# A change to a kernel

A Trainium2 kernel in raw Bass. Each change is traced through the code before it is run; then its result is given, and at the end why.

## The inputs

From the reference program:

~~~python
kernel_name = 'mk_flamingo_gated_d2_seqx_r4_1c288c'
~~~

The reference program's inputs, by name, type and shape:

~~~text
x: float32 [2, 512, 256]
ctx_768: float32 [2, 1024, 192]
mask_BxS2_bk0: bool [2, 1024]
g_xattn: float32 [2]
g_ffn: float32 [2]
L0_xattn_ln_x_g: float32 [192]
L0_xattn_ln_x_b: float32 [192]
L0_xattn_ln_l_g: float32 [256]
L0_xattn_ln_l_b: float32 [256]
L0_xattn_qn_g: float32 [64]
L0_xattn_kn_g: float32 [64]
L0_xattn_Wq: float32 [256, 256]
L0_xattn_Wkv: float32 [512, 192]
L0_xattn_Wlkv: float32 [512, 256]
L0_xattn_Wo: float32 [256, 256]
L0_xattn_bo: float32 [256]
L0_ffn_k0: bool [512, 1024]
L0_ffn_k1: bool [1024, 1024]
L0_ffn_k2: bool [1024, 256]
L0_ffn_s0: float32 []
L0_ffn_s1: float32 []
L0_ffn_s2: float32 []
L1_xattn_Wq: float32 [256, 1024]
L1_xattn_Wk: float32 [192, 1024]
L1_xattn_Wv: float32 [192, 1024]
L1_xattn_Wo: float32 [1024, 256]
L1_xattn_bo: float32 [256]
L1_ffn_gate_w: float32 [16, 256]
L1_ffn_gate_bias: float32 [16]
L1_ffn_w1: float32 [16, 192, 256]
L1_ffn_w2: float32 [16, 256, 192]
L1_ffn_w3: float32 [16, 192, 256]
L1_ffn_ws1: float32 [192, 256]
L1_ffn_ws2: float32 [256, 192]
L1_ffn_ws3: float32 [192, 256]
~~~

## The kernel

This version passes the check below. Parts that the changes do not touch are left out, as marked.

~~~python
from contextlib import ExitStack
import concourse.bass as bass
from concourse import mybir
from concourse.alu_op_type import AluOpType as ALU
F32 = mybir.dt.float32
F32R = mybir.dt.float32r
U8 = mybir.dt.uint8
U32 = mybir.dt.uint32
ACT = mybir.ActivationFunctionType
AX = mybir.AxisListType
P = 128
NB, S, D = 2, 512, 256
KT = D // P
TT = S // P
NCTX, DC = 1024, 192
DC1 = DC - P
CT = NCTX // P
DH = 64
# ... lines 19 to 22 left out
UNITS = 16
BLOCKS = UNITS // 2
# ... lines 25 to 28 left out
LN_EPS = 1e-5
SCALE = DH ** -0.5
BIG = 3.0e38
PROJ_BANKS = [0, 1, 3, 4, 0, 1, 3, 4, 2, 5, 3, 4, 2, 5]
# ... lines 33 to 38 stand in the diff
W1 = {"q": 0, "k": 512, "v": 1024, "wo": 1536}
W1_COLS = 2048
WE_COLS = 768
CHUNK = 1024
R_LN, R_W, R_XC = 0, 4096, 10240
R_AT = 2048
# ... lines 45 to 47 left out
CONST = ["ln_x_g0", "ln_x_g1", "ln_x_b0", "ln_x_b1", "ln_l_g0", "ln_l_g1", "ln_l_b0", "ln_l_b1",
# ... lines 49 to 55 left out
def program(nc, stack, x_d, ctx_d, ctxT_d, mask_d, cst_d, bo_d, gbias_d, w0_d, k0_d, k1_d, k2_d, w1_d,
            gw_d, we_d, eye_d, ones_d, iota_d, out_d, comb_d):
    def sb(name, shape, dt=F32):
        return stack.enter_context(nc.sbuf_tensor(name, shape, dt))
# ... lines 60 to 66 stand in the diff
    half_ones = sb("half_ones", [P, 2])
    tg = sb("tg", [P, 8])
    bo = sb("bo", [P, D])
    st6 = sb("st6", [P, 8, 6])
    mv = sb("mv", [P, 8, 2])
    rstd = sb("rstd", [P, 16])
    nmax = sb("nmax", [P, 8])
    sums = sb("sums", [P, 32])
    rr = sb("rr", [P, 128])
# ... lines 76 to 90 stand in the diff
            self.layer = layer
            nk = NK0 if layer == 0 else NK1
            self.nk, self.kt, self.ng, self.nb = nk, nk // P, nk // 512, nk // 512
            at = R_ATT0 if layer == 0 else R_ATT1
            def take(cols):
                nonlocal at
                at += cols
                return R[:, at - cols:at]
            self.q = take(HG * 512).rearrange("p (j n) -> p j n", j=HG)
            self.k = take(HG * nk).rearrange("p (j n) -> p j n", j=HG)
            self.q_lo = (take(1024) if layer == 1 else R[:, R_LN:R_LN + 1024]).rearrange("p (j n) -> p j n", j=2)
# ... lines 102 to 111 stand in the diff
            self.score = [PS[:, 3 * r:3 * r + self.nb, :].rearrange("p b n -> p (b n)") for r in range(2)]
        def turn(self, u, g_):
            if g_ == 0:
# ... lines 115 to 122 stand in the diff
    h1 = [R[:, 18432 + 8192 * j:18432 + 8192 * (j + 1)].rearrange("p (k n) -> p k n", k=MT) for j in range(2)]
    fw0 = R[:, 34816:36864].rearrange("p (k n) -> p k n", k=KT)
# ... lines 125 to 128 left out
    k0b = FA[:, 2560:3584].bitcast(U8).rearrange("p (k n) -> p k n", k=4)
# ... lines 130 to 138 left out
    gst = wst[:, 1536:1568]
    names = (
# ... lines 141 to 147 stand in the diff
        "gw_split gate_done gate_sig rt_comb rt_turned rt_copied e_split_in e_split_out g_done u_done e_comb e_silu e_full e_hi e_lo e_y "
        "out_ready dve_step act_step pool_step pool_free").split()
    s = {n: sem(n) for n in names}
    def first(eng, name, value):
        if not isinstance(value, int) or value > 0:
            eng.wait_ge(s[name], value)
    class Steps:
        def __init__(self, eng, name):
            self.eng, self.sem, self.base, self.n = eng, s[name], 0, 0
# ... lines 157 to 159 left out
        def wait(self):
            self.eng.wait_ge(self.sem, self.base + self.n)
    mm = nc.tensor.matmul
    eye_ap = eye[:, :]
# ... lines 164 to 175 left out
    def wpair(layer, name, kt, width, a, b, rows=P):
        lo, hi = wcol(layer, name, kt, width, a, b)
        return WH[0:rows, lo:hi], WL[0:rows, lo:hi]
    def context_passes(layer, name, width, a, b, xc, c, z, weights_first):
        w0, w1 = wpair(layer, name, 0, width, a, b), wpair(layer, name, 1, width, a, b)
        x0 = tuple(xc[j][:, 0, c:z] for j in range(2))
# ... lines 182 to 188 stand in the diff
        sp.sem_inc(s["f3_done"], AHEAD_F3)
        sp.sem_inc(s["e_y"], AHEAD_Y)
        sp.sem_inc(s["g_done"], AHEAD_G)
        sp.dma_start(x[:, 0:TT, :], x_d[0].rearrange("(t p) n -> p t n", p=P)).then_inc(s["x_in0"], 16)
        sp.dma_start(cst[:, 0:NC_], cst_d).then_inc(s["cst_in"], 16)
        sp.dma_start(eye[:, :], eye_d).then_inc(s["cst_in"], 16)
# ... lines 195 to 202 stand in the diff
        sp.dma_start(x[:, TT:2 * TT, :], x_d[1].rearrange("(t p) n -> p t n", p=P)).then_inc(s["x_in1"], 16)
# ... lines 204 to 221 stand in the diff
            kt, h = c // 2, c % 2
            for to in ((0,) if kt == 0 else (0, DC1)):
# ... lines 224 to 226 left out
        def ffn_load(m):
            sp.dma_start(k12b[:, m % 2, 0:FF], k1_d[m]).then_inc(s[f"k1_in{m % 2}"], 16)
            sp.dma_start(k12b[:, m % 2, FF:FF + D], k2_d[m]).then_inc(s[f"k1_in{m % 2}"], 16)
# ... lines 230 to 272 left out
    def _(pool):
        step = Steps(pool, "pool_step")
# ... lines 275 to 281 left out
        def copy_queries(L, C, count):
            name = "qk0_hi" if L.layer == 0 else "pj_hi"
            pool.wait_ge(s[name], count)
            for slot in range(HG):
                rows, other = halves[slot % 2]
                pool.sem_inc(s["pool_free"], 1)
                g.tensor_scalar(L.q[other, slot, :], L.q[rows, slot, :].bitcast(F32), 1.0, 0.0, ALU.mult,
# ... lines 289 to 295 stand in the diff
            last = split(WH[:, c * CHUNK:(c + 1) * CHUNK], WL[:, c * CHUNK:(c + 1) * CHUNK], src)
            if c == W0["kv"] // CHUNK + 1:
                step(last)
                step.wait()
                last = stack_low(W0["kv"] + 512, 512)
            last.then_inc(s["w0_split"], 1)
            if c == W0["kv"] // CHUNK + 1:
                pool.wait_ge(s["w0_split"], c + 1)
        for b in range(NB):
            pool.wait_ge(s["ln_xn"], 2 * b + 1)
            pool.wait_ge(s["bo_gated"], 1)
# ... lines 307 to 309 left out
            pool.wait_ge(s["cx_hi"], 4 * b + 4)
            pool.wait_ge(s["bo_added"], b + 1)
            g.tensor_scalar(XC0[0][DC1:P, 1, :], XC0[0][0:DC1, 1, :].bitcast(F32), 1.0, 0.0, ALU.mult,
# ... lines 313 to 320 stand in the diff
                pool.wait_ge(s["f3_done"], AHEAD_F3 + 2 * m - 2)
            step(g.tensor_scalar(fw1[:, m % 2].rearrange("p k n -> p (k n)"), k12b[:, m % 2, 0:FF], 2.0, -1.0, ALU.mult, ALU.add))
            step.wait()
            g.tensor_scalar(fw2[:, m % 2], k12b[:, m % 2, FF:FF + D], 2.0, -1.0, ALU.mult, ALU.add).then_inc(s["fw1_ready"], 1)
            if m == 1:
                for c in range(4):
                    kt, h = c // 2, c % 2
                    pool.wait_ge(s[f"ctxT_in{h}"], 16 if kt == 0 else 48)
                    cols = slice(1024 * h, 1024 * h + 1024)
                    split(XC1[0][:, kt, cols], XC1[1][:, kt, cols], FB[:, cols]).then_inc(s["xc_lo"], 1)
# ... lines 331 to 374 left out
        with pool.Fori(0, ET // 2) as i:
            for r in range(2):
# ... lines 377 to 379 left out
                g.tensor_scalar(ew[r][0][:, 0:512], est[:, r, 0:512], 1.0, 0.0, ALU.mult, ALU.add).then_inc(s["pool_step"], 1)
                pool.wait_ge(s["pool_step"], base + 4 * i + 2 * r + 1)
                g.tensor_tensor(ew[r][1][:, 0:512], est[:, r, 0:512], ew[r][0][:, 0:512].bitcast(F32),
                                ALU.subtract).then_inc(s["e_split_in"], 1)
                pool.wait_ge(s["e_y"], AHEAD_Y + 4 * i + 2 * r - 2)
                pool.sem_inc(s["pool_free"], 1)
                g.tensor_scalar(ew[r][0][:, 512:768], est[:, r, 512:768], 1.0, 0.0, ALU.mult, ALU.add).then_inc(s["pool_step"], 1)
                pool.wait_ge(s["pool_step"], base + 4 * i + 2 * r + 2)
                g.tensor_tensor(ew[r][1][:, 512:768], est[:, r, 512:768], ew[r][0][:, 512:768].bitcast(F32),
# ... lines 389 to 399 stand in the diff
            G0 = L.ng * UNITS * C if L.layer == 0 else 32 * C + 32
# ... lines 401 to 404 left out
            elif L.layer == 0 and u >= 2:
                pe.wait_ge(s["p_lo"], G0 + L.ng * (u - 2) + n + 1)
# ... lines 407 to 412 left out
        def attention(L, b, C, filler=None):
# ... lines 414 to 461 left out
        def out_rows(C):
            pe.wait_ge(s["rspread"], 2 * C + 2)
            for p in range(2):
                for qt in range(TT):
# ... lines 466 to 493 stand in the diff
            pe.wait_ge(s["w0_split"], 3)
            def square_sums(i):
                pe.wait_ge(s["qk0_sq"], 8 * b + i + 1)
# ... lines 497 to 500 left out
                last.then_inc(s["qk0_ss"], 1)
            lat = [(LNH0[:, kt, :], LNL0[:, kt, :]) for kt in range(KT)]
            for i in range(8):
                if i >= 4:
                    pe.wait_ge(s["qk0_sq"], 8 * b + i - 3)
                if i < 2:
                    passes = three([(wpair(0, "q", kt, 256, i * P, i * P + P), lat[kt]) for kt in range(KT)])
                else:
# ... lines 509 to 511 left out
                    else:
                        passes = three([(wpair(0, "lkv", kt, 512, p * P, p * P + P), lat[kt]) for kt in range(KT)])
                group(PS[:, i % 4, :], passes).then_inc(s["qk0_done"], 1)
# ... lines 515 to 521 stand in the diff
                    passes = context_passes(0, "kv", 512, 256, 512, XC0, t * P, t * P + P, False)
                else:
                    c = (t - CT) * P
# ... lines 525 to 530 stand in the diff
                pe.wait_ge(s["qk0_spread"], 8 * b + i + 1)
                for tt in range(TT):
# ... lines 533 to 549 stand in the diff
                pe.wait_ge(s["f_act"], j - 3)
            passes = [(fw0[:, kt, m * P:m * P + P], X[:, kt, h * 512:h * 512 + 512])
                      for kt in range(KT) for X in (LNH, LNL)]
# ... lines 553 to 559 stand in the diff
                pe.wait_ge(s["fw1_ready"], m + 1)
# ... lines 561 to 598 left out
        def heads(g_, more):
            for b in range(NB):
# ... lines 601 to 603 left out
                def next_projections(u):
# ... lines 605 to 608 left out
                    pe.wait_ge(s["expd"], UNITS * C + u)
# ... lines 610 to 614 left out
                if nxt:
                    project(1 - b, J1, range(6, 8))
                    first_scores(C + 1, J1, 0)
                    pe.wait_ge(s["at_norm"], 2 * C + 2)
# ... lines 619 to 625 stand in the diff
            if u == 0:
# ... lines 627 to 647 left out
        pe.wait_ge(s["x_att"], 4 + 4 * NG1)
        for b in range(NB):
            ln_turn(4 * NB + b + 1, LN_BANKS[b])
            pe.wait_ge(s["ln_lo"], 6 * NB + 2 * (b + 1))
        pe.wait_ge(s["gw_split"], 1)
        for t in range(NB * TT):
            c = t * P
            passes = three([((LNH[:, kt, c:c + P], LNL[:, kt, c:c + P]), (gw[0][:, kt, :], gw[1][:, kt, :]))
                            for kt in range(KT)])
# ... lines 657 to 663 stand in the diff
                                       eye_ap)
        last.then_inc(s["rt_turned"], 1)
        pe.wait_ge(s["rt_copied"], 2)
        def gate_up(j, tile, r, h):
# ... lines 668 to 670 left out
            for part in (1, 0):
                c = part * 256
                pairs = [((ew[r][0][:, c + kt * P:c + kt * P + P], ew[r][1][:, c + kt * P:c + kt * P + P]),
# ... lines 674 to 699 left out
    def _(act):
        a_ = nc.scalar.activation
        col = {n: cst[:, i:i + 1] for i, n in enumerate(CONST)}
        def ln_root(n, cols=TT):
            act.wait_ge(s["ln_var"], n)
            a_(rstd[:, 8:8 + cols], rstd[:, 0:cols], ACT.Sqrt).then_inc(s["ln_std"], 1)
        def ln_split(n, b, dst):
            act.wait_ge(s["ln_turned"], n)
            for kt in range(KT):
                a_(dst[:, kt, b * S:b * S + S], PS[:, LN_BANKS[b][kt], :], ACT.Copy).then_inc(s["ln_hi"], 1)
# ... lines 710 to 719 left out
        def attention(L, b, C, filler=None):
# ... lines 721 to 729 left out
            for u in range(UNITS + 3):
                if u >= 4 and u % 2 == 0:
                    out_copy(u // 2 - 2)
                if u < UNITS:
                    for g_ in range(L.ng):
                        G = G0 + L.ng * u + g_
                        act.wait_ge(s["turned"], G + 1)
                        if g_ == 0:
                            first(act, "pv_done", K0 + u // 2 - 1)
                        a_(L.pt[0][:, (u // 2) % 2, 4 * g_:4 * g_ + 4, (u % 2) * P:(u % 2) * P + P],
                           L.turn(u, g_).rearrange("p (t n) -> p t n", t=4), ACT.Copy).then_inc(s["p_hi"], 1)
                if u + 1 < UNITS:
# ... lines 742 to 798 stand in the diff
            a_(hf[:, j % 2, :], PS[:, j % 4, :], ACT.Relu, scale=tg[:, 4:5]).then_inc(s["f_act"], 1)
        with act.Fori(0, MT // 2) as i:
            for c in range(4):
                act.wait_ge(s["f2_done"], 4 * i + c + 1)
                act.wait_ge(s["f_lo"], 2 * MT + 4 * i + c - 1)
                a_(hf[:, c % 2, :], PS[:, c, :], ACT.Relu, scale=tg[:, 5:6]).then_inc(s["f_act"], 1)
        def project_hi(J0, jobs, order=range(14), banks=PROJ_BANKS):
            for n in jobs:
                j = order[n]
                act.wait_ge(s["pj_done"], J0 + n + 1)
                src = PS[:, banks[n], :]
# ... lines 810 to 819 left out
        def heads(g_, more):
            for b in range(NB):
# ... lines 822 to 824 left out
                def next_projections(u):
                    project_hi(J1, {UNITS: range(2), UNITS + 1: range(2, 4)}.get(u, ()))
                attention(L1, b, C, next_projections if nxt else None)
# ... lines 828 to 834 stand in the diff
        ln_root(3 * NB + 1)
# ... lines 836 to 849 left out
        with act.Fori(0, ET // 2) as i:
            for c in range(4):
                act.wait_ge(s["g_done"], AHEAD_G + 4 * i + c + 1)
                a_(silu[:, c % 2, :], PS[:, 2 * (c % 2), :], ACT.Silu).then_inc(s["e_silu"], 1)
                act.wait_ge(s["e_full"], 4 * i + c + 1)
                act.wait_ge(s["e_y"], AHEAD_Y + 4 * i + c - 1)
                a_(eh[:, c % 2, 0, :], hful[:, c % 2, :], ACT.Copy).then_inc(s["e_hi"], 1)
    @block.vector
    def _(dve):
        step = Steps(dve, "dve_step")
# ... lines 860 to 881 stand in the diff
            for kt in range(KT):
                dve.wait_ge(s["ln_hi"], 2 * (n - 1) + kt + 1)
                cols = slice(b * S, b * S + S)
                inc(v.tensor_tensor(LNL[:, kt, cols], PS[:, LN_BANKS[b][kt], :], LNH[:, kt, cols].bitcast(F32), ALU.subtract), "ln_lo")
# ... lines 886 to 897 left out
        def attention(L, b, C, filler=None):
            U0, K0 = UNITS * C, BLOCKS * C
            G0 = L.ng * UNITS * C if L.layer == 0 else 32 * C + 32
            def split(u):
                for g_ in range(L.ng):
                    dve.wait_ge(s["p_hi"], G0 + L.ng * u + g_ + 1)
                    hi, lo = (L.pt[j][:, (u // 2) % 2, 4 * g_:4 * g_ + 4, (u % 2) * P:(u % 2) * P + P] for j in range(2))
                    turned = L.turn(u, g_).rearrange("p (t n) -> p t n", t=4)
                    inc(v.tensor_tensor(lo, turned, hi.bitcast(F32), ALU.subtract), "p_lo")
# ... lines 907 to 914 left out
            def spread_sums():
# ... lines 916 to 919 left out
                for p in range(2):
                    for qh in range(2):
                        src = rr[:, 8 * p + 4 * qh:8 * p + 4 * qh + 4].rearrange("p (h q) -> p q h", h=2)
                        dst = FA[:, 512 * p + 256 * qh:512 * p + 256 * qh + 256].rearrange("p (q h c) -> p q h c", q=2, h=2)
# ... lines 924 to 938 left out
        def out_norm(L, C):
            dve.wait_ge(s["o_sum"], BLOCKS * C + BLOCKS)
# ... lines 941 to 950 stand in the diff
                dve.wait_ge(s["wo_done"], 2 * C + w + 1)
                xt = x[:, b * TT + 2 * w:b * TT + 2 * w + 2, :].rearrange("p t n -> p (t n)")
                inc(v.scalar_tensor_tensor(xt, PS[:, 6 + w, :], tg[:, L.layer:L.layer + 1], xt, ALU.mult, ALU.add), "x_att")
# ... lines 954 to 957 left out
        step(v.tensor_scalar(tg[:, 5:6], cst[:, s0 + 1:s0 + 2], 2.0, None, ALU.mult))
# ... lines 959 to 1016 stand in the diff
                c = 1792 + 512 * (i % 2)
# ... lines 1018 to 1023 stand in the diff
                if i < 8:
                    dve.wait_ge(s["qk0_rb"], 8 * b + i + 1)
                    gain = tg[:, 7:8] if i < 2 else cst[:, q_ + 1:q_ + 2]
                    raw = FA[:, 512 * i:512 * i + 512]
# ... lines 1028 to 1052 stand in the diff
            dve.wait_ge(s["f_hi"], j + 1)
# ... lines 1054 to 1059 stand in the diff
                dve.wait_ge(s["f3_done"], AHEAD_F3 + 4 * i + c - 1)
                ffn_split(2 * MT + 4 * i + c, c % 2, fh2[:, c % 2, 0, :], fh2[:, c % 2, 1, :])
        def x_update(gate, name, banks=range(4)):
# ... lines 1063 to 1068 left out
        def project_lo(J0, jobs, order=range(14), banks=PROJ_BANKS):
            for n in jobs:
                j = order[n]
                dve.wait_ge(s["pj_hi"], J0 + n + 1)
                src = PS[:, banks[n], :]
                if j < 6:
                    for h, (rows, other) in enumerate(halves):
# ... lines 1076 to 1078 left out
                        else:
                            p, cols = (j - 2) // 2, slice((j - 2) % 2 * 512, (j - 2) % 2 * 512 + 512)
# ... lines 1081 to 1086 left out
        def heads(g_, more):
            for b in range(NB):
# ... lines 1089 to 1096 left out
                out_norm(L1, C)
                if nxt:
# ... lines 1099 to 1105 stand in the diff
        dve.wait_ge(s["bo_in"], 32)
        inc(v.tensor_scalar(bo[:, :], bo[:, :], tg[:, 1:2], None, ALU.mult), "bo_gated")
# ... lines 1108 to 1112 left out
        dve.wait_ge(s["ln_turned"], 2 * NB)
# ... lines 1114 to 1271 left out
~~~

## The check

Each version is built for the chip and then run in the instruction-level simulator with its race detector on. The run must end, and the outputs must be finite and agree with the reference within bounds. A version can fail by a data race, a semaphore race, a deadlock, NaN or inf, wrong values, a read of memory that it has not written, or a refusal by the build. The simulator fills memory that was never written with NaN and refuses most reads of bytes that still belong to an earlier tile.

## Change 1, to the kernel above

~~~diff
--- before.py
+++ after.py
@@ -33,6 +33,7 @@
 AHEAD_F3, AHEAD_Y, AHEAD_G = 2, 4, 4
 FIRST_ORDER = [2, 3, 4, 5, 6, 7, 8, 9, 10, 11, 12, 13, 0, 1]
 FIRST_BANKS = [0, 1, 2, 3, 0, 1, 2, 3, 0, 1, 2, 3, 2, 3]
+CTX_BANKS = [3, 4, 2, 5]
 LN_BANKS = [(0, 1), (6, 7)]
 W0 = {"q": 0, "lkv": 512, "kv": 1536, "wo": 2560}
 W0_COLS = 3072
@@ -60,7 +61,6 @@
     def sem(name):
         return stack.enter_context(nc.semaphore(name))
     R = sb("R", [P, R_COLS], F32R)
-    zero = sb("zero", [P, P], F32R)
     x = sb("x", [P, NB * TT, D])
     eye = sb("eye", [P, P])
     cst = sb("cst", [P, 52])
@@ -76,15 +76,22 @@
     FA = sb("FA", [P, 4096])
     FB = sb("FB", [P, 2816])
     wst = sb("wst", [P, 2048])
+    xs = sb("xs", [P, 512])
+    mvc = sb("mvc", [P, 8, 2])
     LNH0 = R[:, R_LN:R_LN + 1024].rearrange("p (k n) -> p k n", k=KT)
     LNL0 = R[:, R_LN + 1024:R_LN + 2048].rearrange("p (k n) -> p k n", k=KT)
     LNH = R[:, R_LN:R_LN + 2048].rearrange("p (k n) -> p k n", k=KT)
     LNL = R[:, R_LN + 2048:R_LN + 4096].rearrange("p (k n) -> p k n", k=KT)
     XC0 = [R[:, R_XC + 2048 * j:R_XC + 2048 * (j + 1)].rearrange("p (k n) -> p k n", k=2) for j in range(2)]
     XC1 = [R[:, R_XC + 4096 * j:R_XC + 4096 * (j + 1)].rearrange("p (k n) -> p k n", k=2) for j in range(2)]
+    zero = R[:, 9728:9728 + P]
     WH = R[:, R_W:R_W + W0_COLS]
     WL = R[:, R_W + W0_COLS:R_W + 2 * W0_COLS]
-    xn = FA[:, 1536:2560].rearrange("p (t n) -> p t n", t=TT)
+    xn = [FA[:, 1536 + D * t:1536 + D * (t + 1)] for t in range(TT)]
+    early = [wst[:, 1536:1792], wst[:, 1792:2048], xs[:, 0:256], xs[:, 256:512]]
+    ctx_v = [buf[:, 0:CT * DC].rearrange("p (t n) -> p t n", t=CT) for buf in (FA, wst)]
+    ctx_aff = [[FB[:, 1792 + 512 * kt:2304 + 512 * kt] for kt in range(2)],
+               [FA[:, 1024 + 512 * kt:1536 + 512 * kt] for kt in range(2)]]
     PS = stack.enter_context(nc.psum_tensor("PS", [P, 8, 512], F32))
     class Attention:
         def __init__(self, layer):
@@ -102,10 +109,10 @@
             self.v = take(self.kt * 512).rearrange("p (t h c) -> p t h c", h=HG, c=P)
             self.pt = [take(2 * self.kt * 256).rearrange("p (r t n) -> p r t n", r=2, t=self.kt) for _ in range(2)]
             if layer == 1:
-                self.at = [take(1024).rearrange("p (j n) -> p j n", j=2) for _ in range(2)]
+                self.at = [[take(1024).rearrange("p (j n) -> p j n", j=2) for _ in range(2)]] * NB
             else:
-                self.at = [R[:, R_AT + 1024 * j:R_AT + 1024 * (j + 1)].rearrange("p (j n) -> p j n", j=2)
-                           for j in range(2)]
+                self.at = [[R[:, at_b + 1024 * j:at_b + 1024 * (j + 1)].rearrange("p (j n) -> p j n", j=2)
+                            for j in range(2)] for at_b in (R_AT, R_XC)]
             self.probs = FA[:, 0:2 * nk].rearrange("p (r n) -> p r n", r=2)
             self.tmp = FA[:, 3072:3584].rearrange("p (r n) -> p r n", r=2)
             self.wo = (W0 if layer == 0 else W1)["wo"]
@@ -115,8 +122,14 @@
                 return PS[:, 6, :]
             return PS[:, 2, :] if self.layer == 1 else PS[:, 3 * (u % 2) + g_, :]
     L0, L1 = Attention(0), Attention(1)
+    halves = [(slice(0, DH), slice(DH, P)), (slice(DH, P), slice(0, DH))]
     def key_block(i):
         return (i, slice(0, 512)) if i < 2 else ((i - 2) // 3, slice((i - 2) % 3 * 512, (i - 2) % 3 * 512 + 512))
+    def key_low(eng, i, h):
+        (rows, other), (p, cols) = halves[h], key_block(i)
+        lo = L0.q_lo[rows, p, cols] if i < 2 else L0.k[other, 2 * p + h, cols]
+        hi = (L0.q if i < 2 else L0.k)[rows, 2 * p + h, cols]
+        return eng.tensor_tensor(lo, FA[rows, 512 * i:512 * i + 512], hi.bitcast(F32), ALU.subtract)
     maskbias = FB[:, 0:NK0]
     mask8 = FB[:, NK0:NK0 + 256].bitcast(U8)
     at32 = FB[:, 1792:2816].rearrange("p (j n) -> p j n", j=2)
@@ -141,7 +154,7 @@
         "x_in0 x_in1 ctx_in mask_in cst_in bo_in w0_in0 w0_in1 w1_in k0_in k1_in0 k1_in1 ctxT_in0 ctxT_in1 gw_in we_in0 we_in1 comb_in0 comb_in1 "
         "comb_out stores zeroed gates bo_gated bo_added w0_split maskbias_ready "
         "ln_var ln_std ln_xn ln_turned ln_aff ln_hi ln_lo cx_var cx_std cx_xn cx_turned cx_aff cx_hi cx_lo "
-        "qk0_done qk0_raw qk0_sq qk0_ss qk0_norm qk0_rr qk0_spread qk0_rb qk0_scaled qk0_hi qk0_lo v0_done v0_hi v0_lo "
+        "qk0_done qk0_raw qk0_sq qk0_ss qk0_norm qk0_rr qk0_spread qk0_rb qk0_scaled qk0_hi qk0_lo qk0_lo_pool v0_done v0_hi v0_lo "
         "scored maxed expd turned p_hi p_lo pv_done o_tmp o_sum rsum rspread rbc at_norm at_hi at_lo wo_done x_att "
         "q_twice cx_twice pj_done pj_hi pj_lo w1q_split w1o_split xc_hi xc_lo "
         "fw0_ready fw1_ready f1_done f2_done f_act f_hi f_lo f3_done x_ffn "
@@ -182,7 +195,6 @@
         pairs = [(w0[0], x0[0]), (w0[1], x0[0]), (w0[0], x0[1]),
                  (w1[0], xc[0][:, 1, c:z]), (w1[0][0:DC1], xc[1][0:DC1, 1, c:z])]
         return pairs if weights_first else [(x_, w) for w, x_ in pairs]
-    halves = [(slice(0, DH), slice(DH, P)), (slice(DH, P), slice(0, DH))]
     block = stack.enter_context(nc.Block())
     @block.sync
     def _(sp):
@@ -195,8 +207,7 @@
         sp.dma_start(cst[:, 20:36], gbias_d.partition_broadcast(P)).then_inc(s["cst_in"], 16)
         sp.dma_start(cst[:, 36:52], iota_d.partition_broadcast(P)).then_inc(s["cst_in"], 16)
         sp.dma_start(half_ones[:, :], ones_d).then_inc(s["cst_in"], 16)
-        ctx_v = FA[:, 0:CT * DC].rearrange("p (t n) -> p t n", t=CT)
-        sp.dma_start(ctx_v, ctx_d[0].rearrange("(t p) n -> p t n", p=P)).then_inc(s["ctx_in"], 16)
+        sp.dma_start(ctx_v[0], ctx_d[0].rearrange("(t p) n -> p t n", p=P)).then_inc(s["ctx_in"], 16)
         sp.dma_start(wst[:, 0:CHUNK], w0_d[:, 0:CHUNK]).then_inc(s["w0_in0"], 16)
         sp.dma_start(wst[:, CHUNK:2 * CHUNK], w0_d[:, CHUNK:2 * CHUNK]).then_inc(s["w0_in1"], 16)
         sp.dma_start(mask8, mask_d[0:1, :].partition_broadcast(P)).then_inc(s["mask_in"], 16)
@@ -204,18 +215,17 @@
         sp.dma_start(bo[:, :], bo_d[0:1, :].partition_broadcast(P)).then_inc(s["bo_in"], 16)
         sp.wait_ge(s["w0_split"], 1)
         sp.dma_start(wst[:, 0:CHUNK], w0_d[:, 2 * CHUNK:3 * CHUNK]).then_inc(s["w0_in0"], 16)
+        sp.wait_ge(s["w0_split"], 3)
+        sp.dma_start(ctx_v[1], ctx_d[1].rearrange("(t p) n -> p t n", p=P)).then_inc(s["ctx_in"], 16)
         sp.wait_ge(s["maskbias_ready"], 1)
         sp.dma_start(mask8, mask_d[1:2, :].partition_broadcast(P)).then_inc(s["mask_in"], 16)
-        sp.wait_ge(s["o_sum"], BLOCKS)
-        sp.wait_ge(s["rbc"], 2)
-        sp.dma_start(ctx_v, ctx_d[1].rearrange("(t p) n -> p t n", p=P)).then_inc(s["ctx_in"], 16)
         sp.wait_ge(s["bo_added"], NB)
         sp.dma_start(bo[:, :], bo_d[1:2, :].partition_broadcast(P)).then_inc(s["bo_in"], 16)
-        sp.wait_ge(s["w0_split"], 3)
-        sp.dma_start(wst[:, 0:W1_COLS], w1_d[0]).then_inc(s["w1_in"], 16)
-        sp.wait_ge(s["rbc"], 4)
+        sp.wait_ge(s["turned"], 2 * UNITS * L0.ng)
         sp.wait_ge(s["o_sum"], 2 * BLOCKS)
         sp.dma_start(k0b, k0_d.rearrange("(k p) n -> p k n", p=P)).then_inc(s["k0_in"], 16)
+        sp.wait_ge(s["ln_turned"], NB + 1)
+        sp.dma_start(wst[:, 0:W1_COLS], w1_d[0]).then_inc(s["w1_in"], 16)
         sp.wait_ge(s["x_att"], 4)
         sp.wait_ge(s["maxed"], 2 * UNITS)
         def context_load(c):
@@ -289,7 +299,6 @@
                                 ALU.add).then_inc(s["q_twice"], 1)
                 pool.wait_ge(s["q_twice"], HG * C + slot + 1)
             pool.sem_inc(s["pool_free"], 1)
-        g.memset(zero[:, :].bitcast(F32), 0.0).then_inc(s["zeroed"], 1)
         for c in range(W0_COLS // CHUNK):
             pool.wait_ge(s[f"w0_in{c % 2}"], 16 * (c // 2 + 1))
             src = wst[:, (c % 2) * CHUNK:(c % 2) * CHUNK + CHUNK]
@@ -313,8 +322,13 @@
                             ALU.add).then_inc(s["cx_twice"], 1)
             pool.wait_ge(s["cx_twice"], b + 1)
             copy_queries(L0, b, 8 * b + 2)
+            for i in range(8):
+                pool.wait_ge(s["qk0_hi"], 8 * b + i + 1)
+                key_low(g, i, 1).then_inc(s["qk0_lo_pool"], 1)
+                pool.wait_ge(s["qk0_lo_pool"], 8 * b + i + 1)
         pool.wait_ge(s["at_lo"], 4)
         pool.wait_ge(s["wo_done"], 4)
+        g.memset(zero.bitcast(F32), 0.0).then_inc(s["zeroed"], 1)
         for m in range(MT):
             pool.wait_ge(s[f"k1_in{m % 2}"], 32 * (m // 2 + 1))
             if m >= 2:
@@ -389,11 +403,11 @@
                                 ALU.subtract).then_inc(s["e_split_out"], 1)
     @block.tensor
     def _(pe):
-        def ln_turn(n, banks=(0, 1)):
+        def ln_turn(n, banks, tokens=xn):
             pe.wait_ge(s["ln_xn"], n)
             for kt in range(KT):
                 for t in range(TT):
-                    last = nc.tensor.transpose(PS[:, banks[kt], t * P:t * P + P], xn[:, t, kt * P:kt * P + P], eye_ap)
+                    last = nc.tensor.transpose(PS[:, banks[kt], t * P:t * P + P], tokens[t][:, kt * P:kt * P + P], eye_ap)
             last.then_inc(s["ln_turned"], 1)
         def scores(L, C, u, n):
             U0 = UNITS * C
@@ -466,28 +480,29 @@
                     c = 512 * p + P * qt
                     last = mm(PS[:, 2 + 3 * p, qt * P:qt * P + P], FA[:, c:c + P], eye_ap, start=True, stop=True)
                 last.then_inc(s["rbc"], 1)
-        def out_project(L, C):
+        def out_project(L, b, C):
             pe.wait_ge(s["at_lo"], 2 * C + 2)
             for w in range(2):
                 for e in range(2):
                     tt = 2 * w + e
-                    pairs = [(tuple(L.at[j][:, p, tt * P:tt * P + P] for j in range(2)),
+                    pairs = [(tuple(L.at[b][j][:, p, tt * P:tt * P + P] for j in range(2)),
                               (WH[:, L.wo + p * D:L.wo + p * D + D], WL[:, L.wo + p * D:L.wo + p * D + D]))
                              for p in range(2)]
                     last = group(PS[:, 6 + w, e * D:e * D + D], three(pairs))
                 last.then_inc(s["wo_done"], 1)
         pe.wait_ge(s["cst_in"], 80)
+        def context_turn(b, gg):
+            pe.wait_ge(s["cx_xn"], b + 1)
+            for kt in range(2):
+                rows = P if kt == 0 else DC1
+                for t in range(4):
+                    last = nc.tensor.transpose(PS[0:rows, CTX_BANKS[2 * gg + kt], t * P:t * P + P],
+                                               ctx_v[b][:, 4 * gg + t, kt * P:kt * P + rows], eye_ap)
+                last.then_inc(s["cx_turned"], 1)
+        ln_turn(2, LN_BANKS[0])
+        context_turn(0, 0)
+        context_turn(0, 1)
         for b in range(NB):
-            ln_turn(2 * b + 2)
-            pe.wait_ge(s["cx_xn"], b + 1)
-            ctx_v = FA[:, 0:CT * DC].rearrange("p (t n) -> p t n", t=CT)
-            for gg in range(2):
-                for kt in range(2):
-                    rows = P if kt == 0 else DC1
-                    for t in range(4):
-                        last = nc.tensor.transpose(PS[0:rows, 2 + 2 * gg + kt, t * P:t * P + P],
-                                                   ctx_v[:, 4 * gg + t, kt * P:kt * P + rows], eye_ap)
-                    last.then_inc(s["cx_turned"], 1)
             pe.wait_ge(s["ln_lo"], 2 * b + 2)
             pe.wait_ge(s["cx_lo"], 4 * b + 4)
             pe.wait_ge(s["cx_twice"], b + 1)
@@ -515,7 +530,7 @@
                 if i >= 1:
                     square_sums(i - 1)
             square_sums(7)
-            for t in range(L0.kt):
+            def value_tile(t):
                 if t >= 3:
                     pe.wait_ge(s["v0_lo"], 12 * b + t - 2)
                 if t < CT:
@@ -525,6 +540,8 @@
                     passes = three([((LNH0[:, kt, c:c + P], LNL0[:, kt, c:c + P]), wpair(0, "lkv", kt, 512, 256, 512))
                                     for kt in range(KT)])
                 group(PS[:, 5 + t % 3, 0:256], passes).then_inc(s["v0_done"], 1)
+            for t in range(3):
+                value_tile(t)
             for i in range(8):
                 if i >= 4:
                     pe.wait_ge(s["qk0_scaled"], 8 * b + i - 3)
@@ -533,17 +550,28 @@
                     c = 1792 + 512 * (i % 2) + tt * P
                     last = mm(PS[:, i % 4, tt * P:tt * P + P], FB[:, c:c + P], eye_ap, start=True, stop=True)
                 last.then_inc(s["qk0_rb"], 1)
+                value_tile(3 + i)
+            value_tile(11)
             pe.wait_ge(s["qk0_lo"], 8 * b + 8)
+            pe.wait_ge(s["qk0_lo_pool"], 8 * b + 8)
             pe.wait_ge(s["v0_lo"], 12 * b + 12)
             attention(L0, b, b)
+            pe.wait_ge(s["expd"], UNITS * (b + 1))
+            pe.wait_ge(s["p_lo"], L0.ng * UNITS * (b + 1))
+            ln_turn(2 * NB + b if b == 0 else 2 * NB + 1, LN_BANKS[0], early)
+            if b == 0:
+                context_turn(1, 0)
             out_rows(b)
-            out_project(L0, b)
-        pe.wait_ge(s["x_att"], 4)
-        for b in range(NB):
-            ln_turn(2 * NB + b + 1, LN_BANKS[b])
+            if b == 0:
+                pe.wait_ge(s["at_norm"], 2)
+                context_turn(1, 1)
+            out_project(L0, b, b)
         pe.wait_ge(s["fw0_ready"], KT)
         for j in range(2 * MT):
             h, m = j // MT, j % MT
+            if j == 4:
+                pe.wait_ge(s["x_att"], 4)
+                ln_turn(2 * NB + 2, LN_BANKS[1])
             if m == 0:
                 pe.wait_ge(s["ln_lo"], 2 * NB + 2 * (h + 1))
             if j >= 4:
@@ -553,7 +581,7 @@
             group(PS[:, j % 4, :], passes).then_inc(s["f1_done"], 1)
         pe.wait_ge(s["zeroed"], 1)
         for w in range(4):
-            last = mm(PS[:, 4 + w, :], zero[:, :], LNH[:, 0, 0:512], start=True, stop=False, skip_group_check=True)
+            last = mm(PS[:, 4 + w, :], zero, LNH[:, 0, 0:512], start=True, stop=False, skip_group_check=True)
         pe.wait_ge(s["f_lo"], 2 * MT)
         def ffn2(j, m, r, h):
             if h == 0:
@@ -619,7 +647,7 @@
                     project(1 - b, J1, range(8, 14))
                 if b == 0:
                     pe.wait_ge(s["w1o_split"], g_ + 1)
-                out_project(L1, C)
+                out_project(L1, b, C)
                 if nxt:
                     first_scores(C + 1, J1, 1)
         def first_scores(C, J1, u):
@@ -657,7 +685,7 @@
             last = group(PS[:, 2, t * E:t * E + E], passes)
         last.then_inc(s["gate_done"], 1)
         for w in range(4):
-            last = mm(PS[:, 4 + w, :], zero[:, :], LNH[:, 0, 0:512], start=True, stop=False, skip_group_check=True)
+            last = mm(PS[:, 4 + w, :], zero, LNH[:, 0, 0:512], start=True, stop=False, skip_group_check=True)
         pe.wait_ge(s["rt_comb"], 1)
         for t in range(NB * TT):
             last = nc.tensor.transpose(PS[0:E, t // TT, (t % TT) * P:(t % TT) * P + P], wst[:, 1600 + t * E:1600 + t * E + E],
@@ -742,57 +770,84 @@
                     exp(L, C, u + 1)
                 elif filler:
                     filler(u)
-        def out_hi(L, C):
+        def out_hi(L, b, C):
             for p in range(2):
                 act.wait_ge(s["at_norm"], 2 * C + p + 1)
-                a_(L.at[0][:, p, :], at32[:, p, :], ACT.Copy).then_inc(s["at_hi"], 1)
+                a_(L.at[b][0][:, p, :], at32[:, p, :], ACT.Copy).then_inc(s["at_hi"], 1)
         act.wait_ge(s["cst_in"], 80)
         a_(tg[:, 0:4], cst[:, CONST.index("gx0"):CONST.index("gx0") + 4], ACT.Tanh).then_inc(s["gates"], 1)
-        for b in range(NB):
-            ln_root(2 * b + 1)
+        def context_root(b):
             act.wait_ge(s["cx_var"], b + 1)
             a_(rr[:, CT:2 * CT], rr[:, 0:CT], ACT.Sqrt).then_inc(s["cx_std"], 1)
-            ln_root(2 * b + 2)
+        def latents(b):
             act.wait_ge(s["ln_turned"], b + 1)
+            first(act, "o_sum", BLOCKS * b)
             for kt in range(KT):
-                first(act, "qk0_lo", 8 * b)
-                a_(FA[:, 2560 + 512 * kt:3072 + 512 * kt], PS[:, kt, :], ACT.Identity,
-                   bias=col[f"ln_l_b{kt}"], scale=col[f"ln_l_g{kt}"]).then_inc(s["ln_aff"], 1)
-                a_(LNH0[:, kt, :], PS[:, kt, :], ACT.Identity,
-                   bias=col[f"ln_l_b{kt}"], scale=col[f"ln_l_g{kt}"]).then_inc(s["ln_hi"], 1)
-            for i in range(4):
-                gg, kt = i // 2, i % 2
-                rows = P if kt == 0 else DC1
-                act.wait_ge(s["cx_turned"], 4 * b + i + 1)
-                first(act, "cx_lo", 4 * b + i - 1)
-                src = PS[0:rows, 2 + 2 * gg + kt, :]
-                gain = dict(bias=col[f"ln_x_b{kt}"][0:rows], scale=col[f"ln_x_g{kt}"][0:rows])
-                a_(FB[0:rows, 1792 + 512 * kt:2304 + 512 * kt], src, ACT.Identity, **gain).then_inc(s["cx_aff"], 1)
-                a_(XC0[0][0:rows, kt, gg * 512:gg * 512 + 512], src, ACT.Identity, **gain).then_inc(s["cx_hi"], 1)
+                gain = dict(bias=col[f"ln_l_b{kt}"], scale=col[f"ln_l_g{kt}"])
+                a_(FA[:, 2560 + 512 * kt:3072 + 512 * kt], PS[:, kt, :], ACT.Identity, **gain).then_inc(s["ln_aff"], 1)
+                a_(LNH0[:, kt, :], PS[:, kt, :], ACT.Identity, **gain).then_inc(s["ln_hi"], 1)
+        def context(b, i):
+            gg, kt = i // 2, i % 2
+            rows = P if kt == 0 else DC1
+            act.wait_ge(s["cx_turned"], 4 * b + i + 1)
+            first(act, "cx_lo", 4 * b + i - 1)
+            src = PS[0:rows, CTX_BANKS[i], :]
+            gain = dict(bias=col[f"ln_x_b{kt}"][0:rows], scale=col[f"ln_x_g{kt}"][0:rows])
+            a_(ctx_aff[b][kt][0:rows, :], src, ACT.Identity, **gain).then_inc(s["cx_aff"], 1)
+            a_(XC0[0][0:rows, kt, gg * 512:gg * 512 + 512], src, ACT.Identity, **gain).then_inc(s["cx_hi"], 1)
+        ln_root(1)
+        context_root(0)
+        ln_root(2)
+        latents(0)
+        for i in range(4):
+            context(0, i)
+        for b in range(NB):
             for i in range(8):
                 act.wait_ge(s["qk0_done"], 8 * b + i + 1)
                 a_(FA[:, 512 * i:512 * i + 512], PS[:, i % 4, :], ACT.Copy).then_inc(s["qk0_raw"], 1)
                 first(act, "qk0_ss", 8 * b + i - 1)
                 a_(FB[:, 1792 + 512 * (i % 2):2304 + 512 * (i % 2)], PS[:, i % 4, :], ACT.Square).then_inc(s["qk0_sq"], 1)
+                if i == 1 and b == 0:
+                    ln_root(3)
+                    context_root(1)
+                elif i == 5 and b == 0:
+                    ln_root(4)
+                elif i == 1:
+                    ln_root(2 * NB + 1)
             act.wait_ge(s["qk0_ss"], 8 * b + 8)
             a_(rr[:, 64:128], PS[:, 4, 0:64], ACT.Sqrt).then_inc(s["qk0_norm"], 1)
-            for t in range(L0.kt):
+            def value_hi(t):
                 act.wait_ge(s["v0_done"], 12 * b + t + 1)
                 a_(L0.v[:, t, :, 0:DH], PS[:, 5 + t % 3, 0:256].rearrange("p (h c) -> p h c", h=HG),
                    ACT.Copy).then_inc(s["v0_hi"], 1)
+            for t in range(3):
+                value_hi(t)
             for i in range(8):
+                value_hi(3 + i)
                 act.wait_ge(s["qk0_scaled"], 8 * b + i + 1)
                 p, cols = key_block(i)
                 for h, (rows, other) in enumerate(halves):
                     last = a_((L0.q if i < 2 else L0.k)[rows, 2 * p + h, cols], FA[rows, 512 * i:512 * i + 512], ACT.Copy)
                 last.then_inc(s["qk0_hi"], 1)
+            value_hi(11)
             act.wait_ge(s["qk0_lo"], 8 * b + 8)
+            act.wait_ge(s["qk0_lo_pool"], 8 * b + 8)
             attention(L0, b, b)
-            out_hi(L0, b)
-        for b in range(NB):
-            ln_root(2 * NB + b + 1)
-            ln_split(NB + b + 1, b, LNH)
+            if b == 0:
+                latents(1)
+                context(1, 0)
+                context(1, 1)
+            else:
+                ln_split(NB + 1, 0, LNH)
+            out_hi(L0, b, b)
+            if b == 0:
+                context(1, 2)
+                context(1, 3)
         for j in range(2 * MT):
+            if j == 2:
+                ln_root(2 * NB + 2)
+            elif j == 6:
+                ln_split(NB + 2, 1, LNH)
             act.wait_ge(s["f1_done"], j + 1)
             if j >= 2:
                 act.wait_ge(s["f_lo"], j - 1)
@@ -828,7 +883,7 @@
                 if nxt:
                     project_hi(J1, range(4, 10))
                     exp(L1, C + 1, 0)
-                out_hi(L1, C)
+                out_hi(L1, b, C)
                 if nxt:
                     project_hi(J1, range(10, 14))
         project_hi(0, range(4), FIRST_ORDER, FIRST_BANKS)
@@ -860,22 +915,37 @@
         v = nc.vector
         def inc(ins, name):
             ins.then_inc(s[name], 1)
-        def norm(n, b, src):
-            for t in range(TT):
+        def statistics(src, tiles, means, var, inv):
+            for t in range(tiles):
                 last = v.bn_stats(st6[:, t, :], src(t))
             step(last)
             step.wait()
-            for t in range(TT):
-                last = v.bn_aggr(mv[:, t, :], st6[:, t, :])
+            for t in range(tiles):
+                last = v.bn_aggr(means[:, t, :], st6[:, t, :])
             step(last)
             step.wait()
-            step(v.tensor_scalar(rstd[:, 4:8], mv[:, 0:TT, 1], LN_EPS, None, ALU.add))
+            step(v.tensor_scalar(var, means[:, 0:tiles, 1], LN_EPS, None, ALU.add))
             step.wait()
-            inc(v.reciprocal(rstd[:, 0:TT], rstd[:, 4:8]), "ln_var")
+            return v.reciprocal(inv, var)
+        def norm_statistics(src):
+            inc(statistics(src, TT, mv, rstd[:, 4:8], rstd[:, 0:TT]), "ln_var")
+        def norm_apply(n, src, dst=xn):
             dve.wait_ge(s["ln_std"], n)
             for t in range(TT):
-                last = v.tensor_scalar(xn[:, t, :], src(t), mv[:, t, 0:1], rstd[:, 8 + t:9 + t], ALU.subtract, ALU.mult)
+                last = v.tensor_scalar(dst[t], src(t), mv[:, t, 0:1], rstd[:, 8 + t:9 + t], ALU.subtract, ALU.mult)
             inc(last, "ln_xn")
+        def norm(n, b, src, dst=xn):
+            norm_statistics(src)
+            norm_apply(n, src, dst)
+        def context_statistics(b):
+            dve.wait_ge(s["ctx_in"], 16 * (b + 1))
+            inc(statistics(lambda t: ctx_v[b][:, t, :], CT, mvc, rr[:, 2 * CT:3 * CT], rr[:, 0:CT]), "cx_var")
+        def context_apply(b):
+            dve.wait_ge(s["cx_std"], b + 1)
+            for t in range(CT):
+                last = v.tensor_scalar(ctx_v[b][:, t, :], ctx_v[b][:, t, :], mvc[:, t, 0:1], rr[:, CT + t:CT + t + 1],
+                                       ALU.subtract, ALU.mult)
+            inc(last, "cx_xn")
         def x_tiles(b):
             return lambda t: x[:, b * TT + t, :]
         def split_norm(n, b):
@@ -941,10 +1011,10 @@
             for p in range(2):
                 dve.wait_ge(s["rbc"], 2 * C + p + 1)
                 inc(v.tensor_tensor(at32[:, p, :], PS[:, 2 + 3 * p, :], at32[:, p, :], ALU.mult), "at_norm")
-        def out_lo(L, C):
+        def out_lo(L, b, C):
             for p in range(2):
                 dve.wait_ge(s["at_hi"], 2 * C + p + 1)
-                inc(v.tensor_tensor(L.at[1][:, p, :], at32[:, p, :], L.at[0][:, p, :].bitcast(F32), ALU.subtract), "at_lo")
+                inc(v.tensor_tensor(L.at[b][1][:, p, :], at32[:, p, :], L.at[b][0][:, p, :].bitcast(F32), ALU.subtract), "at_lo")
         def out_add(L, b, C):
             first(dve, "x_att", 2 * C)
             for w in range(2):
@@ -959,58 +1029,61 @@
         step(v.tensor_tensor(tg[:, 6:7], cst[:, s0 + 2:s0 + 3], tg[:, 2:3], ALU.mult))
         q_ = CONST.index("qn")
         step(v.tensor_scalar(tg[:, 7:8], cst[:, q_:q_ + 1], SCALE, None, ALU.mult))
-        ctx_v = FA[:, 0:CT * DC].rearrange("p (t n) -> p t n", t=CT)
-        for b in range(NB):
-            dve.wait_ge(s[f"x_in{b}"], 16)
-            norm(2 * b + 1, b, x_tiles(b))
-            if b == 0:
-                dve.wait_ge(s["bo_in"], 16)
-                inc(v.tensor_scalar(bo[:, :], bo[:, :], tg[:, 0:1], None, ALU.mult), "bo_gated")
-            dve.wait_ge(s["ctx_in"], 16 * (b + 1))
-            for t in range(CT):
-                last = v.bn_stats(st6[:, t, :], ctx_v[:, t, :])
-            step(last)
-            dve.wait_ge(s["ln_xn"], 2 * b + 1)
-            step.wait()
-            for t in range(CT):
-                last = v.bn_aggr(mv[:, t, :], st6[:, t, :])
-            step(last)
-            step.wait()
-            step(v.tensor_scalar(rr[:, 2 * CT:3 * CT], mv[:, :, 1], LN_EPS, None, ALU.add))
-            step.wait()
-            inc(v.reciprocal(rr[:, 0:CT], rr[:, 2 * CT:3 * CT]), "cx_var")
-            dve.wait_ge(s["cx_std"], b + 1)
-            for t in range(CT):
-                last = v.tensor_scalar(ctx_v[:, t, :], ctx_v[:, t, :], mv[:, t, 0:1], rr[:, CT + t:CT + t + 1],
-                                       ALU.subtract, ALU.mult)
-            inc(last, "cx_xn")
-            dve.wait_ge(s["cx_xn"], b + 1)
-            norm(2 * b + 2, b, lambda t: xn[:, t, :])
+        def latents_lo(b):
+            for kt in range(KT):
+                dve.wait_ge(s["ln_hi"], 2 * b + kt + 1)
+                inc(v.tensor_tensor(LNL0[:, kt, :], FA[:, 2560 + 512 * kt:3072 + 512 * kt],
+                                    LNH0[:, kt, :].bitcast(F32), ALU.subtract), "ln_lo")
+        def context_lo(b, i):
+            gg, kt = i // 2, i % 2
+            rows = P if kt == 0 else DC1
+            cols = slice(gg * 512, gg * 512 + 512)
+            dve.wait_ge(s["cx_hi"], 4 * b + i + 1)
+            inc(v.tensor_tensor(XC0[1][0:rows, kt, cols], ctx_aff[b][kt][0:rows, :],
+                                XC0[0][0:rows, kt, cols].bitcast(F32), ALU.subtract), "cx_lo")
+        def mask_bias(b):
             dve.wait_ge(s["mask_in"], 16 * (b + 1))
             step(v.tensor_scalar(maskbias[:, 0:NCTX], mask8, BIG, -BIG, ALU.mult, ALU.add))
             step(v.memset(maskbias[:, NCTX:NK0], 0.0))
             step.wait()
             inc(v.tensor_copy(nmax[:, 4:5], maskbias[:, 0:1]), "maskbias_ready")
-            for kt in range(KT):
-                dve.wait_ge(s["ln_hi"], 2 * b + kt + 1)
-                inc(v.tensor_tensor(LNL0[:, kt, :], FA[:, 2560 + 512 * kt:3072 + 512 * kt],
-                                    LNH0[:, kt, :].bitcast(F32), ALU.subtract), "ln_lo")
-            for i in range(4):
-                gg, kt = i // 2, i % 2
-                rows = P if kt == 0 else DC1
-                cols = slice(gg * 512, gg * 512 + 512)
-                dve.wait_ge(s["cx_hi"], 4 * b + i + 1)
-                inc(v.tensor_tensor(XC0[1][0:rows, kt, cols], FB[0:rows, 1792 + 512 * kt:2304 + 512 * kt],
-                                    XC0[0][0:rows, kt, cols].bitcast(F32), ALU.subtract), "cx_lo")
+        dve.wait_ge(s["x_in0"], 16)
+        norm(1, 0, x_tiles(0))
+        context_statistics(0)
+        dve.wait_ge(s["ln_xn"], 1)
+        norm_statistics(lambda t: xn[t])
+        context_apply(0)
+        norm_apply(2, lambda t: xn[t])
+        dve.wait_ge(s["bo_in"], 16)
+        inc(v.tensor_scalar(bo[:, :], bo[:, :], tg[:, 0:1], None, ALU.mult), "bo_gated")
+        mask_bias(0)
+        latents_lo(0)
+        for i in range(4):
+            context_lo(0, i)
+        for b in range(NB):
+            if b == 0:
+                dve.wait_ge(s["x_in1"], 16)
+                dve.wait_ge(s["w0_split"], 3)
+                norm_statistics(x_tiles(1))
+                context_statistics(1)
+                norm_apply(3, x_tiles(1), early)
+                dve.wait_ge(s["ln_xn"], 3)
+                norm_statistics(lambda t: early[t])
+                context_apply(1)
+                norm_apply(4, lambda t: early[t], early)
+            else:
+                dve.wait_ge(s["x_att"], 2)
+                dve.wait_ge(s["ln_turned"], NB)
+                norm(2 * NB + 1, 0, x_tiles(0), early)
             dve.wait_ge(s["qk0_norm"], b + 1)
             step(v.tensor_scalar(rr[:, 64:128], rr[:, 64:128], 1e-8, None, ALU.max))
             step.wait()
             inc(v.reciprocal(rr[:, 0:64], rr[:, 64:128]), "qk0_rr")
-            for t in range(L0.kt):
+            dve.wait_ge(s["qk0_rr"], b + 1)
+            def value_lo(t):
                 dve.wait_ge(s["v0_hi"], 12 * b + t + 1)
                 inc(v.tensor_tensor(L0.v[:, t, :, DH:P], PS[:, 5 + t % 3, 0:256].rearrange("p (h c) -> p h c", h=HG),
                                     L0.v[:, t, :, 0:DH].bitcast(F32), ALU.subtract), "v0_lo")
-            dve.wait_ge(s["qk0_rr"], b + 1)
             def spread(i):
                 if i >= 2:
                     dve.wait_ge(s["qk0_rb"], 8 * b + i - 1)
@@ -1018,6 +1091,8 @@
                 inc(v.tensor_copy(FB[:, c:c + 512].rearrange("p (n c) -> p n c", c=DH),
                                   rr[:, 8 * i:8 * i + 8].unsqueeze(2).to_broadcast([P, 8, DH])), "qk0_spread")
             spread(0)
+            for t in range(3):
+                value_lo(t)
             for i in range(8 + 1):
                 if i + 1 < 8:
                     spread(i + 1)
@@ -1028,25 +1103,29 @@
                     inc(v.scalar_tensor_tensor(raw, raw, gain, PS[:, i % 4, :], ALU.mult, ALU.mult), "qk0_scaled")
                 if i >= 1:
                     dve.wait_ge(s["qk0_hi"], 8 * b + i)
-                    p, cols = key_block(i - 1)
-                    for h, (rows, other) in enumerate(halves):
-                        lo = L0.q_lo[rows, p, cols] if i <= 2 else L0.k[other, 2 * p + h, cols]
-                        hi = (L0.q if i <= 2 else L0.k)[rows, 2 * p + h, cols]
-                        last = v.tensor_tensor(lo, FA[rows, 512 * (i - 1):512 * i], hi.bitcast(F32), ALU.subtract)
-                    inc(last, "qk0_lo")
+                    inc(key_low(v, i - 1, 0), "qk0_lo")
+                value_lo(3 + i)
             dve.wait_ge(s["bo_added"], b + 1)
             attention(L0, b, b)
+            if b == 0:
+                latents_lo(1)
+                context_lo(1, 0)
+                context_lo(1, 1)
+            else:
+                split_norm(NB + 1, 0)
             out_norm(L0, b)
-            out_lo(L0, b)
+            out_lo(L0, b, b)
+            if b == 0:
+                context_lo(1, 2)
+                context_lo(1, 3)
+                mask_bias(1)
+            else:
+                dve.wait_ge(s["k0_in"], 16)
+                for kt in range(KT):
+                    inc(v.tensor_tensor(fw0[:, kt, :], k0b[:, kt, :], k0b[:, KT + kt, :], ALU.subtract), "fw0_ready")
             out_add(L0, b, b)
         dve.wait_ge(s["x_att"], 4)
-        for b in range(NB):
-            if b:
-                dve.wait_ge(s["ln_turned"], NB + b)
-            norm(2 * NB + b + 1, b, x_tiles(b))
-            dve.wait_ge(s["k0_in"], 16)
-            inc(v.tensor_tensor(fw0[:, b, :], k0b[:, b, :], k0b[:, KT + b, :], ALU.subtract), "fw0_ready")
-            split_norm(NB + b + 1, b)
+        norm(2 * NB + 2, 1, x_tiles(1))
         def ffn_split(j, r, hi, lo):
             dve.wait_ge(s["f_act"], j + 1)
             inc(v.tensor_copy(hi, hf[:, r, :]), "f_hi")
@@ -1054,6 +1133,8 @@
             inc(v.tensor_tensor(lo, hf[:, r, :], hi.bitcast(F32), ALU.subtract), "f_lo")
         for j in range(2 * MT):
             h, m = j // MT, j % MT
+            if j == 6:
+                split_norm(NB + 2, 1)
             ffn_split(j, j % 2, h1[0][:, m, h * 512:h * 512 + 512], h1[1][:, m, h * 512:h * 512 + 512])
         with dve.Fori(0, MT // 2) as i:
             for c in range(4):
@@ -1099,7 +1180,7 @@
                     project_lo(J1, range(6, 8))
                     maximum(L1, C + 1, 0)
                     project_lo(J1, range(8, 10))
-                out_lo(L1, C)
+                out_lo(L1, b, C)
                 if nxt:
                     project_lo(J1, range(10, 14))
                 out_add(L1, b, C)
~~~

### Trace

1. Hunks in order.
   - Constants: adds `CTX_BANKS = [3, 4, 2, 5]`.
   - Buffers: `zero` becomes `R[:, 9728:9856]`. `xs` and `mvc` are new. `xn` becomes a list, and `early` is `wst[1536:2048]` plus `xs`. `ctx_v[1]` is `wst[0:1536]`, and `ctx_aff[1]` is `FA[1024:2048]`.
   - `L0.at` is per batch, at R 2048 and R 10240. `key_low` and the semaphore `qk0_lo_pool` are new.
   - SP: the second context load moves up behind `w0_split` 3. `k0` waits on `turned`/`o_sum`, and `w1` waits on `ln_turned` 3.
   - Pool: does the h=1 half of `key_low`; the memset of `zero` moves.
   - PE: context and LN turns for batch 1 move behind attention 0, value tiles interleave with the rb transposes, and the last LN turn sits at j == 4.
   - ACT and DVE: the matching reorder, with split statistics and apply functions.

2. Reuse of `wst`. Chunk 1 (1024:2048) and chunk 2 (0:1024) are both consumed at `w0_split` 3. SP waits for that before `ctx_v[1]`, and DVE waits for it before writing `early`. The `w1` load waits for `ln_turned` 3, the PE turn of `early` in b = 1, and `context_turn(1, 1)` precedes that turn on PE. The Trainium skill's TensorE page says matmuls start and complete in program order, so these bytes are free.

3. LN counts. `ln_xn` goes 1, 2 (batch 0), 3, 4 (batch 1, `early`), 5, 6. PE waits 2, then `2*NB + b` = 4, then 5, then 6. `ln_turned` goes 1, 2, 3, 4. `latents(1)` needs 2, `ln_split(NB + 1, ...)` needs 3, and `ln_split(NB + 2, ...)` needs 4. The counts agree.

4. Does ACT/DVE deadlock in b = 0? DVE posts `ln_var` 3 and `cx_var` 2 before `norm_apply(3)`. ACT serves both roots at i = 1. `ln_var` 4 is served at i = 5, and the PE projections leading there wait on `qk0_sq`, not on DVE. No cycle.

5. Value interleave. PE `value_tile(3+i)` needs `v0_lo` 12b+i+1. For i = 0, tile 0 is among the three done before the loop. For i = 4, `v0_lo` 5 comes from `value_lo(4)`, at DVE i = 1. For i = 7, `v0_lo` 8 comes from DVE i = 4. Tile 11 needs `v0_lo` 9, DVE i = 5. DVE covers 3 to 11 in nine trips, and ACT covers 3 to 10 plus `value_hi(11)`. This progresses.

6. Do value tiles of b = 1 overwrite banks 6 and 7 while `out_add(0)` reads them? The old LN turn that ordered this is gone. However, ACT at b = 1, i = 1 runs `ln_root(2 * NB + 1)`, waiting for `ln_var` 5. DVE posts that after `dve.wait_ge(s["x_att"], 2)`. PE's later `square_sums` wait on ACT's subsequent `qk0_sq`, and value tiles follow `square_sums(7)`. An indirect chain, but it holds.

7. Banks after attention 0. Waits on `expd` and `p_lo` cover readers of score and turn banks. The LN turn uses 0 and 1, and `context_turn(1, 0)` uses 3 and 4. `out_rows` uses 2 and 5, and `context_turn(1, 1)` rewrites those after `at_norm` 2. `out_project` uses 6 and 7. No two engines meet in one bank on the printed lines.

8. Split key work. Pool waits `qk0_hi`, reads `FA` and writes other partitions, without PSUM. Both inputs start at partition 64. ACT and PE wait `qk0_lo_pool` 8b+8 before attention, so DVE's `scored` work follows as well. Each block has both halves covered.

9. `L0.at[1]` at R 10240 overlays `XC0[0]`, whose last PE readers are the value tiles. `split_norm(3)` writes LNL at 2048 and up; `at[0]` was read by `out_project` 0, before `wo_done` 2. The `zero` view overlays the low `wo` columns (7168+2560 = 9728), and its memset waits `wo_done` 4. Whether `ew`, `fw1` or `fw2` touch 9728 is in omitted lines.

10. `k0b` is `FA[2560:3584]`. `turned` 2*16*ng frees the probabilities and `o_sum` 16 frees `tmp`. `out_rows` reads `FA[0:1024]`, so losing the `rbc` wait is harmless. For `hf`, which is written while `xn` is turned at j == 4, the location is in omitted lines.

11. FFN order. ACT handles j = 0 and 1, then `ln_root(6)`, while DVE sits in `norm(6)`. PE j = 0..3 waits on no activation. PE j = 4 turns into banks 6 and 7, whose readers ended at `x_att` 4. At j = 6 both splits run, and PE j = 8 needs `ln_lo` 8. It advances.

12. The moved context DMA and its semaphore. Lines: `sp.dma_start(ctx_v[0], ...).then_inc(s["ctx_in"], 16)`, then `w0_split` 1, a w0 load, `sp.wait_ge(s["w0_split"], 3)`, then `sp.dma_start(ctx_v[1], ...).then_inc(s["ctx_in"], 16)`. DVE's consumer is `dve.wait_ge(s["ctx_in"], 16 * (b + 1))`, so 16 for batch 0. Is the first load known complete before the second may increment?

13. Following the chain: `w0_split` 3 comes from Pool, whose printed chunk loop waits only on `w0_in0`/`w0_in1` and its own steps. No printed SP wait before the second load depends on `ctx_in` or on DVE's context work. `maskbias_ready` 1 would imply it, but comes after the DMA. The removed waits `o_sum` BLOCKS and `rbc` 2 used to supply this order. Queue position does not help: the Trainium skill's DMA page says completion is not FIFO per issuing engine, and that two in-flight DMAs sharing a semaphore can satisfy the first's wait early.

14. Hence `ctx_in` >= 16 can be met by the second DMA, or by a mixture, while `ctx_v[0]` is unfinished. The bytes differ (`FA` against `wst`), so the first violation is on the semaphore; `bn_stats` on `FA` unprotected is its consequence. Comparison: `mask_in` is reissued after `maskbias_ready` 1, which followed the wait on `mask_in`; `w0_in0` is reissued after `w0_split` 1, which followed its wait; x uses separate `x_in0`/`x_in1`. Only `ctx_in` lacks such an edge.

15. Weighing. Counts, banks and overlays close on the printed lines, apart from the unseen places. The shared `ctx_in` has no ordering edge on any schedule, so a race detector should meet it at DVE's first context wait or at the second increment. The forecast is a semaphore race; the remaining chance of passing lies in the detector treating loads from one queue as ordered.

Verdict before the run: it fails with a semaphore race (chance of passing: 14 in 100).

### Result

The version failed with a data race.

~~~text
RaceCondition: Single-core race (core 0)
READ(R) without proper synchronization with prior op WRITE(R) which is Pool instruction #22, but this READ is only synchronized with Pool instructions through #17.
Prior Instruction I-263 :  PL TensorTensor wait:S[qk0_hi]>=1 out=[dt.float32r@R_set+2621440:[[40960, 64], [1, 512]]] in=[dt.float32@FA_set+262144:[[4096, 64], [1, 512]], dt.float32@R_set+2636288:[[40960, 64], [1, 512]]] op=AluOpType.subtract  update:S[qk0_lo_pool]++1
Current Instruction I-799 :  PE Matmult wait:S[v0_lo]>=6 out=[dt.float32@PS_set+3584:[[4096, 128], [1, 256]]] in=[dt.float32r@R_set+4864:[[40960, 128], [1, 256]], dt.float32r@R_set:[[40960, 128], [1, 128]]] start_tensor_calc=True stop_tensor_calc=False tile_size=(128, 128) tile_position=(0, 0) 
~~~

## Trying a fix

The message names two instructions. Pool's `key_low(g, 0, 1)` waits `qk0_hi` 1 and writes 64 partitions at R 0:512, which is `q_lo`. PE then reads R 0:128 as stationary operand with WH column 768 (4864 - 4096), output bank 7, wait `v0_lo` 6: `value_tile(8)`, reading `LNH0[:, 0, 0:128]`. `q_lo` and `LNH0` are both R 0:1024. The change interleaves tiles 3 to 11 with the key work, so tiles 8 to 11 read latents after blocks 0 and 1 overwrote them; DVE's h=0 half has the same slip. A wait alone before PE's read would read wrong data. All four latent tiles must precede `q_lo`. ACT's `value_hi(3)` already precedes `qk0_hi` 1, so doing tiles 8 to 11 in slots 0 to 3 orders both writers.

~~~diff
--- before.py
+++ after.py
@@ -531,7 +531,8 @@
                     square_sums(i - 1)
             square_sums(7)
-            def value_tile(t):
-                if t >= 3:
-                    pe.wait_ge(s["v0_lo"], 12 * b + t - 2)
+            def value_tile(n):
+                t = (n + CT) % L0.kt
+                if n >= 3:
+                    pe.wait_ge(s["v0_lo"], 12 * b + n - 2)
                 if t < CT:
                     passes = context_passes(0, "kv", 512, 256, 512, XC0, t * P, t * P + P, False)
@@ -540,5 +541,5 @@
                     passes = three([((LNH0[:, kt, c:c + P], LNL0[:, kt, c:c + P]), wpair(0, "lkv", kt, 512, 256, 512))
                                     for kt in range(KT)])
-                group(PS[:, 5 + t % 3, 0:256], passes).then_inc(s["v0_done"], 1)
+                group(PS[:, 5 + n % 3, 0:256], passes).then_inc(s["v0_done"], 1)
             for t in range(3):
                 value_tile(t)
@@ -819,5 +820,5 @@
             def value_hi(t):
                 act.wait_ge(s["v0_done"], 12 * b + t + 1)
-                a_(L0.v[:, t, :, 0:DH], PS[:, 5 + t % 3, 0:256].rearrange("p (h c) -> p h c", h=HG),
+                a_(L0.v[:, (t + CT) % L0.kt, :, 0:DH], PS[:, 5 + t % 3, 0:256].rearrange("p (h c) -> p h c", h=HG),
                    ACT.Copy).then_inc(s["v0_hi"], 1)
             for t in range(3):
@@ -1083,6 +1084,7 @@
             def value_lo(t):
                 dve.wait_ge(s["v0_hi"], 12 * b + t + 1)
-                inc(v.tensor_tensor(L0.v[:, t, :, DH:P], PS[:, 5 + t % 3, 0:256].rearrange("p (h c) -> p h c", h=HG),
-                                    L0.v[:, t, :, 0:DH].bitcast(F32), ALU.subtract), "v0_lo")
+                tile = (t + CT) % L0.kt
+                inc(v.tensor_tensor(L0.v[:, tile, :, DH:P], PS[:, 5 + t % 3, 0:256].rearrange("p (h c) -> p h c", h=HG),
+                                    L0.v[:, tile, :, 0:DH].bitcast(F32), ALU.subtract), "v0_lo")
             def spread(i):
                 if i >= 2:
~~~

Slot 3 is the last latent tile; `v0_done` 12b+4 reaches ACT before `qk0_hi` 8b+1, so Pool and DVE write `q_lo` after every read of `LNH0`. Counts and banks still follow the slot, and all three engines use one rotation, so no new deadlock appears. Context tiles only read `XC0`, which stays until attention ends. The remaining risk is a fault hidden later: batch 1, the `hf` and `zero` overlays in left-out lines, or `ctx_in`. Chance of passing: 72 in 100.

The patched version passed the check.

The run confirms that the rotated tile order closes the race and that the outputs agree with the reference; the patched version was not run on a chip. The patch cures the fault and keeps the interleave and the split key work. "All four latent tiles must precede `q_lo`" holds only while `q_lo` shares columns 0:1024 with `LNH0`; moving `q_lo` to columns free at that time would also do.

## Why change 1 failed

The rule is the code's own: `LNH0` has to outlive its last value-tile read, because the unchanged `self.q_lo` line reuses its columns.

In the earlier kernel every value tile was issued before the first rb transpose, and `qk0_rb`, `qk0_scaled` and `qk0_hi` led from there to the low-half writes.

A chip would be harmed. DVE runs `key_low(v, 0, 0)` and `key_low(v, 1, 0)` before `value_lo(5)`, so the lower partitions of both `LNH0` halves are already overwritten when tile 8 reads them.

The trace in hindsight. Step 5 tested the interleave only by `v0_lo` counts and never asked what `value_tile` 8 to 11 read. Step 9 checked overlays of `at`, `XC0` and `zero` but not `q_lo`. The printed `R[:, R_LN:R_LN + 1024]` in `self.q_lo` and in `LNH0` would have shown the alias. Step 8 said Pool "writes other partitions"; for i < 2 it writes `q_lo[rows, ...]`, the same rows, and the step's claim of coverage looked only at attention.

Steps 13 to 15 blamed `ctx_in`. The patched version keeps those lines and passes. Step 13 overlooked an edge: the first context load and the `w0_in0` load behind it are both 128-partition SP loads, so each uses 16 engines. The Trainium skill's DMA page says an engine's semaphore increment lands only after every earlier write from that engine. Pool's wait for `w0_in0` 16 before `w0_split` 1 therefore implies that the first context load has landed.

So step 13's "Queue position does not help", step 14's claim that the second DMA can help to meet `ctx_in` >= 16 while `ctx_v[0]` is unfinished, its "Only `ctx_in` lacks such an edge", and step 15's "no ordering edge on any schedule" were false. Step 15's claim that the overlays close on the printed lines was false too, since the `q_lo` and `LNH0` alias is printed.

To carry over. When reads are moved later past writers in a kernel that carves views from one buffer, list every view over the columns read, including reuse defined in unchanged lines, and check that each writer is ordered after the last moved read of the bytes it writes.
